# A change to a kernel

A Trainium2 kernel in raw Bass. Each change is traced through the code before it is run; then its result is given, and at the end why.

## The inputs

From the reference program:

~~~python
kernel_name = 'mk_sandwich_d2_jaxref_r8_e1aa6a'
~~~

The reference program's inputs, by name, type and shape:

~~~text
L0_attn_x: float32 [2, 1024, 512]
L0_attn_w_q: float32 [512, 512]
L0_attn_w_k: float32 [512, 512]
L0_attn_w_v: float32 [512, 512]
L0_attn_w_o: float32 [512, 512]
L0_ffn_gate_w: int32 [1376, 512]
L0_ffn_gate_s: float32 [1376, 1]
L0_ffn_up_w: int32 [1376, 512]
L0_ffn_up_s: float32 [1376, 1]
L0_ffn_down_w: int32 [512, 1376]
L0_ffn_down_s: float32 [512, 1]
L1_attn_Wqkv: float32 [512, 544]
L1_attn_Wo: float32 [512, 512]
L1_ffn_W: float32 [512, 512]
L1_ffn_b: float32 [512]
L1_ffn_A: float32 [8, 512, 16]
L1_ffn_B: float32 [8, 16, 512]
L1_ffn_p_scores: float32 [8]
~~~

## The kernel

This version passes the check below. Parts that the changes do not touch are left out, as marked.

~~~python
import itertools
from contextlib import ExitStack
import numpy as np
import concourse.bass as bass
from concourse import mybir
F32 = mybir.dt.float32
F32R = mybir.dt.float32r
BF16 = mybir.dt.bfloat16
I32 = mybir.dt.int32
ALU = mybir.AluOpType
ACT = mybir.ActivationFunctionType
AX = mybir.AxisListType
P = 128
BATCH, SEQ, D = 2, 1024, 512
TOK = BATCH * SEQ
NT = TOK // P
DC = D // P
BLK = 512
NB = TOK // BLK
TB = BLK // P
HEADS, HD = 32, 16
GH = 4
NG = HEADS // GH
ITS = BATCH * NG
HALF = 512
KT = SEQ // P
QT = HALF // P
SCALE = HD ** -0.5
FF = 1376
FT = -(-FF // P)
FLAST = FF - (FT - 1) * P
LN_EPS = 1e-5
ER = 128
# ... lines 34 to 41 left out
GS = GH // SIDES
# ... lines 43 to 55 left out
    if causal:
        out = [out.pop(-1 if n % 2 else 0) for n in range(len(out))]
    return out
def split_product(pe, out, left, right, start, stop):
    pe.matmul(out, left[0], right[0], start=start, stop=False)
# ... lines 61 to 74 stand in the diff
        self.stats = sb(f"stats{tag}", [P, TB, 6], F32)
        self.mv = sb(f"mv{tag}", [P, TB, 2], F32)
        self.rstd = sb(f"rstd{tag}", [P, TB], F32)
        self.tp = ps(f"tp{tag}", [P, 2, DC, P], F32)
        self.loaded = sems("x_loaded")
        self.summed, self.meaned, self.padded, self.rooted, self.inverted, self.normed = (
            sems(n) for n in ("ln_stats", "ln_mean", "ln_var_eps", "ln_root", "ln_rstd", "ln_out"))
        self.turned, self.high_out, self.ready = sems("xn_turned"), sems("xhT_ready"), sems("xT_ready")
    def arrived(self, nb):
        return self.loaded, 16 * (nb + 1)
    def parts(self, nb, c, cols=slice(0, BLK)):
        b = nb % self.buffers
        return self.high[:, b, c, cols], self.low[:, b, c, cols]
def load_block(sp, n, x, nb, free=None):
    if nb:
        sp.wait_ge(n.loaded, 16 * nb)
    if free:
        sp.wait_ge(*free)
    sp.dma_start(n.block(nb), x[BLK * nb:BLK * (nb + 1), :].rearrange("(t p) d -> p t d", p=P)
                 ).then_inc(n.loaded, 16)
def norm_stats(dve, n, nb):
    dve.wait_ge(*n.arrived(nb))
    for i in range(TB):
        dve.bn_stats(n.stats[:, i, :], n.block(nb)[:, i, :]).then_inc(n.summed, 1)
    dve.wait_ge(n.summed, TB * (nb + 1))
    for i in range(TB):
        dve.bn_aggr(n.mv[:, i, :], n.stats[:, i, :]).then_inc(n.meaned, 1)
    dve.wait_ge(n.meaned, TB * (nb + 1))
    dve.tensor_scalar(n.mv[:, :, 1], n.mv[:, :, 1], LN_EPS, None, ALU.add).then_inc(n.padded, 1)
def norm_apply(dve, n, nb):
    dve.wait_ge(n.rooted, nb + 1)
    dve.reciprocal(n.rstd[:, :], n.rstd[:, :]).then_inc(n.inverted, 1)
    dve.wait_ge(n.inverted, nb + 1)
    if nb:
        dve.wait_ge(n.turned, TB * nb)
    for i in range(TB):
        dve.tensor_scalar(n.xn[:, i, :], n.block(nb)[:, i, :], n.mv[:, i, 0:1], n.rstd[:, i:i + 1],
                          ALU.subtract, ALU.mult).then_inc(n.normed, 1)
def norm_vector(dve, n, nb):
    norm_stats(dve, n, nb)
    norm_apply(dve, n, nb)
# ... lines 116 to 142 stand in the diff
        self.raw, self.high, self.low, self.order = {}, {}, {}, list(aps)
        self.aps = aps
        self.chunks = {k: ap.shape[0] // P for k, ap in aps.items()}
        self.loaded = {k: sems(f"{k}_loaded") for k in aps}
        self.high_out, self.ready = sems("weights_high"), sems("weights_ready")
        for k, ap in aps.items():
            shape = [P, ap.shape[0] // P, ap.shape[1]]
            self.raw[k] = (raws or sb)(f"{k}_raw{tag}", shape, F32)
            self.high[k], self.low[k] = (sb(f"{k}_{x}{tag}", shape, F32R) for x in ("high", "low"))
    def load(self, sp):
        for k, ap in self.aps.items():
            sp.dma_start(self.raw[k][:, :, :], ap.rearrange("(c p) e -> p c e", p=P)).then_inc(self.loaded[k], 16)
# ... lines 155 to 159 left out
    def split_high(self, act, keys):
        for k in keys:
            act.wait_ge(self.loaded[k], 16)
            for c in range(self.chunks[k]):
                act.activation(self.high[k][:, c, :], self.raw[k][:, c, :], ACT.Copy).then_inc(self.high_out, 1)
    def split_low(self, dve, keys):
        for k in keys:
            for c in range(self.chunks[k]):
                dve.wait_ge(self.high_out, self.count(k) - self.chunks[k] + c + 1)
                dve.tensor_tensor(self.low[k][:, c, :], self.raw[k][:, c, :], self.high[k][:, c, :].bitcast(F32),
                                  ALU.subtract).then_inc(self.ready, 1)
    def split_piece(self, pool, i):
        k = self.order[0]
        pool.wait_ge(self.loaded[k], 16 * (i + 1))
        pool.tensor_copy(self.high[k][:, i, :], self.raw[k][:, i, :]).then_inc(self.high_out, 1)
        pool.wait_ge(self.high_out, i + 1)
        pool.tensor_tensor(self.low[k][:, i, :], self.raw[k][:, i, :], self.high[k][:, i, :].bitcast(F32),
                           ALU.subtract).then_inc(self.ready, 1)
# ... lines 178 to 184 left out
def store_block(sp, r, n, out, nb):
    sp.wait_ge(r.added, TB * (nb + 1))
    if nb:
        sp.wait_ge(r.stored, 16 * nb)
    sp.dma_start(out[BLK * nb:BLK * (nb + 1), :].rearrange("(t p) d -> p t d", p=P), n.block(nb)
                 ).then_inc(r.stored, 16)
def store_last(sp, r, n, out):
    nb = NB - 1
    sp.wait_ge(r.stored, 16 * nb)
    for i in range(TB):
        sp.wait_ge(r.added, TB * nb + i + 1)
        sp.dma_start(out[BLK * nb + P * i:BLK * nb + P * (i + 1), :], n.block(nb)[:, i, :]).then_inc(r.stored, 16)
    sp.wait_ge(r.stored, 16 * (nb + TB))
class BlockResidual:
    def __init__(self, sb, sems, tag, buffers=1):
        self.y = sb(f"y{tag}", [P, buffers, TB, D], F32)
        self.stats = sb(f"ystats{tag}", [P, TB, 6], F32)
        self.mv = sb(f"ymv{tag}", [P, TB, 2], F32)
        self.rstd = sb(f"yrstd{tag}", [P, TB], F32)
        self.buffers = buffers
        self.summed, self.meaned, self.padded, self.rooted, self.inverted, self.normed, self.added = (
            sems(n) for n in ("y_stats", "y_mean", "y_var_eps", "y_root", "y_rstd", "y_normed", "x_added"))
        self.stored = sems("x_stored")
# ... lines 208 to 221 left out
def block_residual_apply(dve, r, nb):
# ... lines 223 to 225 left out
    for i in range(TB):
        dve.tensor_scalar(r.tile(nb, i), r.tile(nb, i), r.mv[:, i, 0:1], r.rstd[:, i:i + 1],
                          ALU.subtract, ALU.mult).then_inc(r.normed, 1)
def block_residual_add(pool, r, n, nb):
    pool.wait_ge(*n.arrived(nb))
    for i in range(TB):
        pool.wait_ge(r.normed, TB * nb + i + 1)
        x = n.block(nb)[:, i, :]
# ... lines 234 to 247 stand in the diff
        self.vrows = slice(first_v[2], P)
        self.vwide = first_v[3] if self.turned_v else D
        self.vout = late(f"vout{tag}", [P, TB, self.vwide // 2 if self.turned_v else D], F32)
        self.vt = late(f"vt{tag}", [P, BLK], F32) if self.turned_v else None
        self.w = Weights(weights, sems, tag, w_aps, raws)
        self.made, self.vt_out = sems("product_made"), sems("v_rows_ready")
        self.hi_out, self.low_out, self.v_out = sems("part0_ready"), sems("parts_ready"), sems("v_ready")
        self.stored = [sems(f"stored{i}") for i in range(3)]
    def stores(self, u, nb):
        return self.stored[u % 3], 16 * (nb * (self.n_out // 3) + u // 3 + 1)
    def stored_block(self, engine, nb):
# ... lines 259 to 264 stand in the diff
            return self.low_out, nb * self.ns + self.splits.index(u) + 1
        return self.v_out, nb * self.nv + self.vs.index(u) + 1
    def bank_free(self, u, nb):
        ring = 6 if nb < NB - 1 else self.LAST
        if u >= ring:
            return self.taken(u - ring, nb)
        return self.taken(self.n_out + u - ring, nb - 1) if nb else None
    def others_left(self, pe):
        pe.wait_ge(self.n.ready, TB * NB)
# ... lines 274 to 278 left out
    def store(self, sp, nb, u):
        o = self.outputs[u]
        sp.wait_ge(*self.taken(u, nb))
        if u in self.splits:
            s = self.splits.index(u)
            src = self.parts[o[3]:o[3] + o[4], s, :, :].bitcast(F32)
        else:
            s = self.vs.index(u)
            src = self.vout[:, :, :] if o[4] else self.vout[:, s, :].rearrange("p (g c) -> p g c", g=NG)
        if nb or u >= 3:
            sp.wait_ge(*(self.stores(u - 3, nb) if u >= 3 else self.stores(self.n_out + u - 3, nb - 1)))
        sp.dma_start(o[-1](nb, s), src).then_inc(self.stored[u % 3], 16)
    def copy(self, act, nb, u):
        o, bank = self.outputs[u], self.banks[:, self.bank(u, nb), :]
        act.wait_ge(self.made, nb * self.n_out + u + 1)
        if nb:
            act.wait_ge(*self.stores(u, nb - 1))
        if self.turned_v and u == 0:
            if nb:
                act.wait_ge(self.made, nb * self.n_out)
            act.activation(self.vt[self.vrows, :], bank[self.vrows, :], ACT.Copy).then_inc(self.vt_out, 1)
        if u in self.splits:
            rows = slice(o[3], o[3] + o[4])
            act.activation(self.parts[rows, self.splits.index(u), 0, :], bank[rows, :], ACT.Copy,
                           scale=o[5]).then_inc(self.hi_out, 1)
        elif o[4]:
            act.activation(self.vout[:, :, :], bank[:, 0:TB * self.vwide].rearrange(
                "p (t c) -> p t c", t=TB)[:, :, self.vwide // 2:], ACT.Copy).then_inc(self.v_out, 1)
        else:
            act.activation(self.vout[:, self.vs.index(u), :], bank[:, :], ACT.Copy).then_inc(self.v_out, 1)
    def low(self, dve, nb, s):
        u = self.splits[s]
        o = self.outputs[u]
        rows = slice(o[3], o[3] + o[4])
        dve.wait_ge(self.hi_out, nb * self.ns + s + 1)
        dve.scalar_tensor_tensor(out=self.parts[rows, s, 1, :], in0=self.banks[rows, self.bank(u, nb), :], scalar=o[5],
                                 in1=self.parts[rows, s, 0, :].bitcast(F32), op0=ALU.mult, op1=ALU.subtract
                                 ).then_inc(self.low_out, 1)
    def piece(self, pe, nb, u, c):
        o, bank, n, w = self.outputs[u], self.banks[:, self.bank(u, nb), :], self.n, self.w
        if c == 0:
            if nb == 0:
                pe.wait_ge(w.ready, w.count(o[1]))
# ... lines 322 to 328 left out
        if o[4] and u in self.vs:
            ins = pe.transpose(bank[:, c * self.vwide:(c + 1) * self.vwide], self.vt[self.vrows, c * P:(c + 1) * P],
                               self.ident[self.vrows, self.vrows])
        elif u in self.splits:
            ins = split_product(pe, bank, w.parts(o[1], c, slice(o[2], o[2] + P)), n.parts(nb, c), c == 0, c == DC - 1)
        else:
            t = self.vs.index(u)
            ins = split_product(pe, bank, n.parts(nb, c, slice(t * P, (t + 1) * P)),
                                w.parts(o[1], c, slice(o[2], o[2] + o[3])), c == 0, c == DC - 1)
        if c == DC - 1:
            ins.then_inc(self.made, 1)
# ... lines 340 to 352 stand in the diff
            for u in range(self.n_out):
# ... lines 354 to 393 stand in the diff
    top = MAIN + bias_rows
    rows = top + SHIFT
    kh = 1 if causal else GS
    vh = 1 if causal else GH
    ring, n_st = 3, 3
    qst = fixed_sb(f"q_stack{tag}", [P, 3, 2, GS, HALF], F32R)
# ... lines 400 to 425 left out
    TURNS = 2 * ITS
    UNITS = GH * QT
# ... lines 428 to 437 left out
        before = []
# ... lines 439 to 442 left out
    before, units_at = plan_units()
    slot_of, slot_before = [], []
    holder, at = {}, 0
    for n, (t, qt, h) in enumerate(units):
        wide = 2 if key_width(t % 2, qt) > HALF else 1
        at += at % wide
        banks = [(at + j) % 4 for j in range(wide)]
# ... lines 450 to 456 left out
    def step_order(i):
        _, _, _, first, diagonal = steps[i]
# ... lines 459 to 482 left out
    def heads_of(i):
        last = ("mask", 1) if steps[i][4] else ("key",)
# ... lines 485 to 492 left out
    tiles_at, last = quiet + 1, TURNS - 1
# ... lines 494 to 498 left out
    def plan_ahead():
        order, given = [], 0
# ... lines 501 to 519 left out
    def place(t):
        it, half = divmod(t, 2)
        at = slice(SIDE * (it % 2), SIDE * (it % 2) + SIDE)
        cols = slice(SEQ * (it // NG) + HALF * half, SEQ * (it // NG) + HALF * half + HALF)
# ... lines 524 to 526 left out
    with nc.Block() as block:
# ... lines 528 to 538 left out
        def _(sp):
# ... lines 540 to 556 left out
            def fetch(t):
                at, _, _, slot = place(t)
# ... lines 559 to 575 left out
            def spread_inverse(t):
                at, _, _, slot = place(t)
# ... lines 578 to 646 left out
        def _(pool):
# ... lines 648 to 657 left out
            def divide(t):
                _, chunk, cols, slot = place(t)
# ... lines 660 to 716 left out
        def _(act):
            def take_max(t):
# ... lines 719 to 722 left out
                turned = st_ps[0:UNITS, n % n_st, 0:P]
                act.activation(mparts[:, 0, :], turned, ACT.Copy, scale=-1.0).then_inc(m_high, 1)
                act.activation(mrow[:, :], turned, ACT.Copy, scale=-1.0).then_inc(st_used, 1)
            def exps(i):
                first = steps[i][3]
                order = heads_of(i)
# ... lines 729 to 765 left out
        def _(dve):
# ... lines 767 to 833 left out
        def _(pe):
            def row_scores(n, part):
# ... lines 836 to 843 left out
                ins = pe.matmul(s_ps[:, slot_of[n] + part, 0:b - a], qst[at, it % 3, half, h % GS, qt * P:(qt + 1) * P],
# ... lines 845 to 847 left out
            def key_scores(i, h):
# ... lines 849 to 853 left out
                ins = pe.matmul(st_ps[:, n % n_st, first:HALF], kst[at, it % 3, h % kh, kt * P:(kt + 1) * P],
# ... lines 855 to 857 left out
            def mask_keys(i, h, a):
# ... lines 859 to 861 left out
                ins = pe.matmul(st_ps[:, n % n_st, first:first + wide], halves[at, a, :], masks[at, a, 0:wide],
# ... lines 863 to 872 left out
            def values(i, a, b):
                it, half, kt, first, _ = steps[i]
# ... lines 875 to 881 left out
                for h in range(GH):
                    ins = pe.matmul(o_ps[32 * h:32 * h + 32, a:b], vone[:, it % 2, kt, h % vh, :],
# ... lines 884 to 886 left out
            def value_parts(i):
                it, half, kt, first, _ = steps[i]
# ... lines 889 to 909 left out
            for i, (it, half, kt, *_) in enumerate(steps):
# ... lines 911 to 916 left out
                order = step_order(i)
# ... lines 918 to 949 left out
class Output:
    SLOTS = NT // 2
    def __init__(self, sb, load_sb, rest_sb, sems, tag, x, wo_ap, power, first):
        self.x, self.power, self.first = x, power, first
        self.on = sb(f"on{tag}", [P, DC, TOK], F32)
        self.w = Weights(load_sb, sems, tag, {"wo": wo_ap})
        self.xt = load_sb(f"xt{tag}", [P, self.SLOTS, D], F32)
        self.xu = rest_sb(f"xu{tag}", [P, self.SLOTS, D], F32)
        self.onh = sb(f"onhT{tag}", [P, 3, DC, P], F32R)
        self.onl = sb(f"onlT{tag}", [P, 3, DC, P], F32R)
        self.stats = sb(f"ystats{tag}", [P, 4, 6], F32)
        self.mv = sb(f"ymv{tag}", [P, 4, 2], F32)
        self.rstd = sb(f"yrstd{tag}", [P, 4], F32)
        self.shift = sb(f"yshift{tag}", [P, 4], F32)
        self.yn = sb(f"yn{tag}", [P, 2, D], F32)
        self.x_first, self.x_loaded, self.x_last, self.high_out, self.ready, self.made = (sems(n) for n in (
            "x_first_loaded", "x_loaded", "x_last_loaded", "ohT_ready", "oT_ready", "y_made"))
        self.summed, self.meaned, self.padded, self.rooted, self.shifted, self.normed, self.added = (sems(n) for n in (
            "y_stats", "y_mean", "y_var_eps", "y_rstd", "y_shift", "y_normed", "x_added"))
# ... lines 969 to 977 left out
    def load(self, engine, t):
        if t:
            engine.wait_ge(*self.x_in(t - 1))
        engine.dma_start(self.tile(t), self.x[P * t:P * (t + 1), :]).then_inc(self.x_first, 16)
    def load_rest(self, engine):
        for nb, landed in ((NB // 2, self.x_loaded), (NB // 2 + 1, self.x_last)):
            engine.dma_start(self.block(nb), self.x[BLK * nb:BLK * (nb + 1), :].rearrange("(t p) d -> p t d", p=P)
                             ).then_inc(landed, 16)
    def tile_piece(self, pe, t, c, y_ps):
# ... lines 987 to 992 left out
        ins = split_product(pe, y_ps[:, t % 4, :], (self.onh[:, t % 3, c, :], self.onl[:, t % 3, c, :]),
                            self.w.parts("wo", c, slice(0, D)), c == 0, c == DC - 1)
        if c == DC - 1:
            ins.then_inc(self.made, 1)
# ... lines 997 to 1003 left out
    def tile_low(self, dve, t):
# ... lines 1005 to 1007 left out
        dve.tensor_tensor(self.onl[:, t % 3, :, :], self.on[:, :, t * P:(t + 1) * P],
                          self.onh[:, t % 3, :, :].bitcast(F32), ALU.subtract).then_inc(self.ready, 1)
    def tile_stats(self, dve, t, y_ps):
# ... lines 1011 to 1013 left out
        if t >= 4:
            dve.wait_ge(self.normed, t - 3)
# ... lines 1016 to 1018 left out
    def tile_norm(self, dve, t, y_ps):
# ... lines 1020 to 1022 left out
        dve.tensor_scalar(self.yn[:, t % 2, :], y_ps[:, t % 4, :], self.mv[:, t % 4, 0:1],
                          self.rstd[:, t % 4:t % 4 + 1], ALU.subtract, ALU.mult).then_inc(self.normed, 1)
# ... lines 1025 to 1028 left out
    def tile_scale(self, act, t, y_ps):
        act.wait_ge(self.shifted, t - self.first + 1)
        act.wait_ge(self.added, t - 1)
        act.activation(self.yn[:, t % 2, :], y_ps[:, t % 4, :], ACT.Identity, bias=self.shift[:, t % 4:t % 4 + 1],
                       scale=self.rstd[:, t % 4:t % 4 + 1]).then_inc(self.normed, 1)
    def tile_root(self, pool, t):
        pool.wait_ge(self.padded, t + 1)
        if t >= 4:
            pool.wait_ge(self.normed, t - 3)
        pool.tensor_tensor(self.rstd[:, t % 4:t % 4 + 1], self.mv[:, t % 4, 1:2], self.power[:, 0:1], ALU.pow
                           ).then_inc(self.rooted, 1)
    def tile_add(self, pool, t):
        pool.wait_ge(self.normed, t + 1)
# ... lines 1042 to 1044 left out
class Follower:
# ... lines 1046 to 1065 left out
    def norm_tiles(self, act, tiles, out):
        n = self.n
        act.wait_ge(n.inverted, 1)
        for i in tiles:
            act.activation(n.xn[:, i, :], out.tile(i), ACT.Identity, bias=self.shift[:, i:i + 1],
                           scale=n.rstd[:, i:i + 1]).then_inc(n.normed, 1)
# ... lines 1072 to 1086 left out
    def scalar_tile(self, act, t, out):
        if t in (6, 7):
            self.norm_tiles(act, range(2 * t - 12, 2 * t - 10), out)
        if t in (8, 10):
            norm_high(act, self.n, 0, range(t - 8, t - 6))
        if t in self.weights_at:
            self.weights_high(act, self.weights_at.index(t))
    def tensor_tile(self, pe, t):
        if t in (7, 9):
            norm_turn(pe, self.n, self.ident, 0, range(t - 7, t - 5))
# ... lines 1097 to 1104 stand in the diff
        self.n.arrived = lambda nb: (out.added, TB * (nb + 1)) if nb < 2 else (self.n.loaded, 16 * (nb - 1))
        self.shift = slack_sb(f"shift{tag}", [P, TB], F32)
        self.r = BlockResidual(fixed_sb, sems, tag)
        self.y_ps, self.g_ps, self.u_ps = banks[:, 0:TB, :], banks[:, 6, :], banks[:, 7, :]
        self.frows = [P] * (FT - 1) + [FLAST]
        self.scales = []
        for name, shape, ap in (("sg", [P, FT], gate_s), ("su", [P, FT], up_s), ("ds", [P, D], down_s)):
# ... lines 1112 to 1119 left out
        for sb, j0, j1, cols in ((fixed_sb, 0, 2, P), (weights_sb, 2, 8, P), (late_sb, 8, 10, P), (late_sb, 10, 11, FLAST)):
            t = sb(f"wgu{j0}{tag}", [P, j1 - j0, 2, 2, DC, cols], F32R)
            self.gate_up.update({j: (t, j - j0) for j in range(j0, j1)})
        for sb, j0, j1 in ((fixed_sb, 0, 1), (turn_sb, 1, 7), (rest_sb, 7, 11)):
# ... lines 1124 to 1126 left out
        self.kept = sems("x_kept")
        (self.g_made, self.u_made, self.silu_out, self.h_out, self.hh_out, self.hl_out, self.y_made, self.y_scaled,
         self.tile_made) = (sems(k) for k in ("gate", "up", "silu_ready", "h_ready", "h_high", "h_low", "y_made",
                                              "y_scaled", "y_tile_made"))
        self.landed = [sems(f"w_landed{i}") for i in range(4)]
        self.pieces, self.piece_of = [], {}
        def gate_up_piece(j0, j1):
            cols = slice(j0 * P, min(j1 * P, FF))
# ... lines 1135 to 1150 left out
            down_piece(j - 1, j + 1)
        gate_up_piece(10, FT)
        down_piece(9, 10)
        down_piece(10, FT)
        self.ahead = ((0, 1), (2, 3), (4,))
# ... lines 1156 to 1161 stand in the diff
        slot = i % 4
        room = self.land[0:rows, slot, :] if slot < 2 else self.r.y[0:rows, 0, 2 * slot - 4:2 * slot - 2, :].rearrange(
            "p a c -> p (a c)").bitcast(I32)
        return room[:, 0:middle * cols].rearrange("p (m c) -> p m c", m=middle)
    def landed_piece(self, i):
# ... lines 1167 to 1172 left out
    def high(self, act, which):
# ... lines 1174 to 1176 left out
    def low(self, dve, which):
        for i in which:
            dve.wait_ge(self.w_high, i + 1)
            dve.tensor_tensor(self.pieces[i][3], self.landed_piece(i), self.pieces[i][2].bitcast(F32),
                              ALU.subtract).then_inc(self.w_low, 1)
# ... lines 1182 to 1190 left out
    def keep(self, pool, nb, out):
        pool.wait_ge(out.added, TB * (nb + 1))
        if nb > 2:
            pool.wait_ge(self.kept, 16 * (nb - 2))
        pool.dma_start(self.x[BLK * nb:BLK * (nb + 1), :].rearrange("(t p) d -> p t d", p=P), out.block(nb)
                       ).then_inc(self.kept, 16)
# ... lines 1197 to 1203 left out
    def sync(self, sp, out):
# ... lines 1205 to 1207 left out
        for nb in range(NB - 1):
            store_block(sp, r, n, self.x_out, nb)
            if nb + 2 < NB:
                sp.wait_ge(self.kept, 16 * (nb + 1))
                if nb:
                    sp.wait_ge(n.loaded, 16 * nb)
# ... lines 1214 to 1220 stand in the diff
            block_residual_add(pool, self.r, self.n, nb)
    def scalar(self, act, out):
        n, r = self.n, self.r
        act.wait_ge(self.s_loaded, 16 * 3)
        for nb in range(NB):
            for j, k in enumerate(self.frows):
                c = nb * FT + j
                act.wait_ge(self.g_made, c + 1)
                if c:
                    act.wait_ge(self.h_out, c)
                act.activation(self.silu[0:k, :], self.g_ps[0:k, :], ACT.Silu, scale=self.sg[0:k, j:j + 1]
                               ).then_inc(self.silu_out, 1)
                act.wait_ge(self.h_out, c + 1)
                if c >= 2:
# ... lines 1235 to 1237 left out
                    else:
                        act.wait_ge(self.y_made, (FT - 1) * old_nb + old_j + 1)
                act.activation(self.hh[0:k, c % 2, :], self.h[0:k, :], ACT.Copy).then_inc(self.hh_out, 1)
                if nb == 0 and j == 0:
                    act.wait_ge(out.made, NT)
                    act.wait_ge(out.added, NT)
                if nb == 0 and j == 5:
                    act.wait_ge(self.kept, 16 * 2)
                if nb == 0:
# ... lines 1247 to 1257 stand in the diff
        for nb in range(NB):
            for j, k in enumerate(self.frows):
                c = nb * FT + j
                dve.wait_ge(self.u_made, c + 1)
                dve.wait_ge(self.silu_out, c + 1)
                if c:
                    dve.wait_ge(self.hl_out, c)
                dve.scalar_tensor_tensor(out=self.h[0:k, :], in0=self.u_ps[0:k, :], scalar=self.su[0:k, j:j + 1],
                                         in1=self.silu[0:k, :], op0=ALU.mult, op1=ALU.mult).then_inc(self.h_out, 1)
                dve.wait_ge(self.hh_out, c + 1)
                dve.tensor_tensor(self.hl[0:k, c % 2, :], self.h[0:k, :], self.hh[0:k, c % 2, :].bitcast(F32),
                                  ALU.subtract).then_inc(self.hl_out, 1)
                if nb == 0:
                    self.low(dve, self.during.get(j, ()))
                if nb and j == 1:
# ... lines 1273 to 1284 stand in the diff
                dve.wait_ge(self.tile_made, TB * nb + i + 1)
                dve.tensor_tensor(r.tile(nb, i), self.y_ps[:, i, :], self.ds[:, :], ALU.mult).then_inc(self.y_scaled, 1)
# ... lines 1287 to 1292 stand in the diff
            k, c = self.frows[j], nb * FT + j
            t, a = self.down[j]
            if nb == 0:
                pe.wait_ge(self.w_low, self.piece_of["d", j])
            pe.wait_ge(self.hl_out, c + 1)
            if nb and j == 0:
                pe.wait_ge(self.y_scaled, TB * nb)
            if nb == 0 and j == 0:
                pe.wait_ge(out.normed, NT)
            for i in range(TB):
                cols = slice(i * P, (i + 1) * P)
                ins = split_product(pe, self.y_ps[:, i, :], (self.hh[0:k, c % 2, cols], self.hl[0:k, c % 2, cols]),
                                    (t[0:k, a, 0, :], t[0:k, a, 1, :]), j == 0, j == FT - 1)
                if j == FT - 1:
                    ins.then_inc(self.tile_made, 1)
            if j < FT - 1:
                ins.then_inc(self.y_made, 1)
        for nb in range(NB):
            pe.wait_ge(n.ready, TB * (nb + 1))
            for j, k in enumerate(self.frows):
                c = nb * FT + j
                t, a = self.gate_up[j]
                for g, bank, old, made in ((0, self.g_ps, self.silu_out, self.g_made), (1, self.u_ps, self.h_out, self.u_made)):
                    if c:
                        pe.wait_ge(old, c)
                    if nb == 0:
                        pe.wait_ge(self.w_low, self.piece_of["gu", j])
                    for d in range(DC):
# ... lines 1321 to 1333 stand in the diff
                 ident, w_ap, b_ap, a_ap, bm_ap, p_ap):
        self.x_out, self.ident = x_out, ident
        tp = banks[:, 4:6, :].rearrange("p b (c q) -> p b c q", c=DC)
        self.n = Norm(fixed_sb, lambda *_: tp, sems, tag, x=out.block, small_sb=slack_sb)
# ... lines 1338 to 1345 left out
        self.r = BlockResidual(late_sb, sems, tag, buffers=2)
# ... lines 1347 to 1354 left out
        (self.c_loaded, self.u_made, self.u_scaled, self.uh_out, self.u_out, self.z_made, self.m_made, self.z_out,
         self.m_out) = (sems(k) for k in ("bias_loaded", "u_made", "u_scaled", "uh_ready", "uT_ready", "z_made", "m_made",
# ... lines 1357 to 1367 left out
    def sync_first(self, sp, out):
        sp.wait_ge(out.w.ready, out.w.total)
# ... lines 1370 to 1372 left out
        for nb in range(NB - 1):
# ... lines 1374 to 1376 left out
        for nb in range(NB):
            block_residual_add(pool, self.r, self.n, nb)
    def scalar(self, act, out):
# ... lines 1380 to 1382 left out
        for nb in range(NB):
            act.wait_ge(self.u_made, nb + 1)
# ... lines 1385 to 1439 left out
        for nb in range(NB):
# ... lines 1441 to 1466 left out
    def tensor(self, pe, out):
        n, w = self.n, self.w
        for nb in range(NB):
            pe.wait_ge(n.ready, TB * (nb + 1))
            if nb:
                pe.wait_ge(self.u_scaled, nb)
            else:
                pe.wait_ge(w.ready, w.count("a"))
            for c in range(DC):
                ins = split_product(pe, self.u_ps[:, :], w.parts("a", c, slice(0, ER)), n.parts(nb, c),
                                    c == 0, c == DC - 1)
            ins.then_inc(self.u_made, 1)
            if nb == 0:
                pe.wait_ge(w.ready, w.count("bm"))
                pe.wait_ge(out.normed, NT)
            for i in range(TB):
                t = TB * nb + i
                cols = slice(i * P, (i + 1) * P)
                if t >= 2:
                    pe.wait_ge(self.z_out, t - 1)
                for c in range(DC):
                    ins = split_product(pe, self.z_ps[:, t % 2, :], n.parts(nb, c, cols),
                                        w.parts("w", c, slice(0, D)), c == 0, c == DC - 1)
                ins.then_inc(self.z_made, 1)
# ... lines 1491 to 1493 left out
                split_product(pe, self.m_ps[:, t % 2, :], (self.uh[:, nb % 2, cols], self.ul[:, nb % 2, cols]),
                              w.parts("bm", 0, slice(0, D)), True, True).then_inc(self.m_made, 1)
                if i in (1, 2) and nb < NB - 1:
                    norm_turn(pe, n, self.ident, nb + 1, range(2 * i - 2, 2 * i))
def build(nc, x, w_q, w_k, w_v, w_o, gate_w, gate_s, up_w, up_s, down_w, down_s, wqkv, wo1, w1, b1, a1, bm1,
          p1, ident_in, ramp_in, halves_in, masks_in, power_in, fixed_k, bias_q_in, out):
    with ExitStack() as whole:
        xs = [x] + [nc.dram_tensor(f"x{k}", (TOK, D), F32, kind="Internal").ap() for k in range(1, 3)] + [out]
        ident = whole.enter_context(nc.sbuf_tensor("ident", [P, P], F32))
        halves = whole.enter_context(nc.sbuf_tensor("halves", [P, 2, P], BF16))
        masks = whole.enter_context(nc.sbuf_tensor("masks", [P, 2, P], BF16))
        power = whole.enter_context(nc.sbuf_tensor("power", [P, TB], F32))
        turns = [nc.dram_tensor(f"turns{l}", (2 * ITS, GH, 2, HD, HALF), F32, kind="Internal").ap() for l in range(2)]
        inverses = [nc.dram_tensor(f"inverses{l}", (2 * ITS, GH, HALF), F32, kind="Internal").ap() for l in range(2)]
        q_parts = [nc.dram_tensor(f"q_parts{l}", (2, ITS, GH * HD, SEQ), F32, kind="Internal").ap() for l in range(2)]
        k_parts = [nc.dram_tensor("k_parts0", (2, ITS, GH * HD, SEQ), F32, kind="Internal").ap(),
                   nc.dram_tensor("k_parts1", (2, BATCH, HD, SEQ), F32, kind="Internal").ap()]
        bias_copy = nc.dram_tensor("bias_copy", (NG, SIDES, ALIBI, 2, GS * HALF), F32, kind="Internal").ap()
        v_rows = [nc.dram_tensor("v_rows0", (ITS, P, KT, GH * HD), F32, kind="Internal").ap(),
                  nc.dram_tensor("v_rows1", (BATCH, P, KT, HD), F32, kind="Internal").ap()]
# ... lines 1514 to 1531 left out
        def phase():
# ... lines 1533 to 1535 left out
            def sb(name, shape, dt):
                return ctx.enter_context(nc.sbuf_tensor(name, shape, dt))
            def ps(name, shape, dt):
                return ctx.enter_context(nc.psum_tensor(name, shape, dt))
            def sems(name):
                mine.append(nc.alloc_semaphore(f"{name}_{number}"))
# ... lines 1542 to 1546 left out
            return ctx, sb, ps, sems
        out0 = [("split", "q", j * P, 0, P, SCALE, store_parts(q_parts[0], j)) for j in range(DC)]
# ... lines 1549 to 1551 left out
        out1 = [("split", "qkv", kv, P - 2 * HD, HD, 1.0, store_k1)]
        out1 += [("split", "qkv", j * P, 0, P, SCALE, store_parts(q_parts[1], j)) for j in range(DC)]
        out1 += [("v", "qkv", P - 2 * HD, 2 * HD, True, store_v1)]
        copied = [(bias_copy.rearrange("g u r f t -> (g u r f) t"), bias_q_in)]
        def memory(at):
            def sb(name, shape, dt):
                t = nc.alloc_sbuf_tensor_at(name, shape, dt, offset=sb.end)
                sb.end += -(-int(np.prod(shape[1:])) * (2 if dt == BF16 else 4) // 32) * 32
# ... lines 1560 to 1565 stand in the diff
                v = q_parts[layer].rearrange("c i (u j d) (f t) -> c i u d f j t", u=SIDES, d=HD, f=2)
                return v[c, it, u]
            def heads_k(c, it, u):
                if layer:
                    return k_parts[1][c, one(it // NG)].rearrange("b d (j t) -> (b d) j t", j=1)
                v = k_parts[0].rearrange("c i (u j d) t -> c i u d j t", u=SIDES, d=HD)
                return v[c, one(it), u].rearrange("i d j t -> (i d) j t")
            def v_of(it):
                return v_rows[layer][one(it // NG if layer else it)].rearrange("i p k c -> (i p) k c")
            def bias_q(it, u):
                return bias_copy[it % NG, u].rearrange("r f (j t) -> r f j t", j=GS)
            ctx, sb, ps, sems = phase()
# ... lines 1578 to 1595 stand in the diff
                ramp = nc.alloc_sbuf_tensor_at(f"ramp{tag}", [P, SEQ], F32, offset=nc.sbuf_usable_end // 32 * 32 - 4 * SEQ) if layer else None
                consts = [(ramp[:, :], ramp_in)] if layer else [(ident[:, :], ident_in), (halves[:, :, :], halves_in),
                                                                (masks[:, :, :], masks_in), (power[:, :], power_in)]
# ... lines 1599 to 1605 stand in the diff
                                                 late_at, early_at + 4 * NT // 2 * D)):
                    assert region.end <= end, (region.end, end)
                attention(nc, fixed_sb, steps_sb, turn_sb, named(tag), tag, banks, layer == 1, proj, heads_q, heads_k, v_of,
                          out_stage, following, turns[layer], inverses[layer], ident, ramp, halves, masks, fixed_k, bias_q,
                          consts, () if layer else copied)
def shape_constants():
# ... lines 1612 to 1614 left out
    def parts(a):
        high = rounded(a)
        return [high, rounded(a.astype(np.float32) - high)]
    later = np.arange(P)[None, :] > np.arange(P)[:, None]
# ... lines 1619 to 1663 left out
~~~

## The check

Each version is built for the chip and then run in the instruction-level simulator with its race detector on. The run must end, and the outputs must be finite and agree with the reference within bounds. A version can fail by a data race, a semaphore race, a deadlock, NaN or inf, wrong values, a read of memory that it has not written, or a refusal by the build. The simulator fills memory that was never written with NaN and refuses most reads of bytes that still belong to an earlier tile.

## Change 1, to the kernel above

~~~diff
--- before.py
+++ after.py
@@ -61,14 +61,15 @@
     pe.matmul(out, left[0], right[1], start=False, stop=False)
     return pe.matmul(out, left[1], right[0], start=False, stop=stop)
 class Norm:
-    def __init__(self, sb, ps, sems, tag, buffers=2, blocks=2, x=None, xn_sb=None, small_sb=None):
+    def __init__(self, sb, ps, sems, tag, buffers=2, blocks=2, x=None, xn_sb=None, small_sb=None,
+                 high_sb=None):
         if x is None:
             self.x = sb(f"x{tag}", [P, blocks, TB, D], F32)
             self.block = lambda nb: self.x[:, nb % blocks, :, :]
         else:
             self.block = x
         self.xn = (xn_sb or sb)(f"xn{tag}", [P, TB, D], F32)
-        self.high = sb(f"xhT{tag}", [P, buffers, DC, BLK], F32R)
+        self.high = (high_sb or sb)(f"xhT{tag}", [P, buffers, DC, BLK], F32R)
         self.low = sb(f"xlT{tag}", [P, buffers, DC, BLK], F32R)
         self.buffers = buffers
         sb = small_sb or sb
@@ -116,27 +117,30 @@
 def norm_root(act, n, nb):
     act.wait_ge(n.padded, nb + 1)
     act.activation(n.rstd[:, :], n.mv[:, :, 1], ACT.Sqrt).then_inc(n.rooted, 1)
-def norm_turn(pe, n, ident, nb, tiles=range(TB)):
+def norm_turn(pe, n, ident, nb, tiles=range(TB), tp=None):
+    tp = n.tp if tp is None else tp
     for i in tiles:
         t = TB * nb + i
         pe.wait_ge(n.normed, t + 1)
         if t >= 2:
             pe.wait_ge(n.ready, t - 1)
         for c in range(DC):
-            ins = pe.transpose(n.tp[:, i % 2, c, :], n.xn[:, i, c * P:(c + 1) * P], ident[:, :])
+            ins = pe.transpose(tp[:, i % 2, c, :], n.xn[:, i, c * P:(c + 1) * P], ident[:, :])
         ins.then_inc(n.turned, 1)
-def norm_high(act, n, nb, tiles=range(TB)):
+def norm_high(act, n, nb, tiles=range(TB), tp=None):
+    tp = n.tp if tp is None else tp
     for i in tiles:
         t = TB * nb + i
         act.wait_ge(n.turned, t + 1)
-        act.activation(n.high[:, nb % n.buffers, :, i * P:(i + 1) * P], n.tp[:, i % 2, :, :],
+        act.activation(n.high[:, nb % n.buffers, :, i * P:(i + 1) * P], tp[:, i % 2, :, :],
                        ACT.Copy).then_inc(n.high_out, 1)
-def norm_low(dve, n, nb, tiles=range(TB)):
+def norm_low(dve, n, nb, tiles=range(TB), tp=None):
+    tp = n.tp if tp is None else tp
     for i in tiles:
         t = TB * nb + i
         dve.wait_ge(n.high_out, t + 1)
         cols = slice(i * P, (i + 1) * P)
-        dve.tensor_tensor(n.low[:, nb % n.buffers, :, cols], n.tp[:, i % 2, :, :],
+        dve.tensor_tensor(n.low[:, nb % n.buffers, :, cols], tp[:, i % 2, :, :],
                           n.high[:, nb % n.buffers, :, cols].bitcast(F32), ALU.subtract).then_inc(n.ready, 1)
 class Weights:
     def __init__(self, sb, sems, tag, aps, raws=None):
@@ -234,14 +238,16 @@
         pool.tensor_tensor(x, x, r.tile(nb, i), ALU.add).then_inc(r.added, 1)
 class Project:
     LAST = 3
-    def __init__(self, weights, early, late, sems, tag, banks, raws, x, ident, w_aps, outputs):
+    def __init__(self, weights, early, late, sems, tag, banks, raws, x, ident, w_aps, outputs, high_sb=None, xn_sb=None):
         self.x, self.ident, self.outputs, self.banks = x, ident, outputs, banks
         self.n_out = len(outputs)
         self.splits = [u for u, o in enumerate(outputs) if o[0] == "split"]
         self.vs = [u for u, o in enumerate(outputs) if o[0] == "v"]
         self.ns, self.nv = len(self.splits), len(self.vs)
         assert self.splits == list(range(self.ns)) and self.vs and self.n_out % 3 == 0
-        self.n = Norm(early, lambda *_: banks[:, 0:2, :].rearrange("p b (c q) -> p b c q", c=DC), sems, tag)
+        self.n = Norm(early, lambda *_: banks[:, 0:2, :].rearrange("p b (c q) -> p b c q", c=DC), sems, tag,
+                      high_sb=high_sb, xn_sb=xn_sb)
+        self.head = high_sb is not None
         self.parts = late(f"parts{tag}", [P, self.ns, 2, BLK], F32R)
         first_v = outputs[self.vs[0]]
         self.turned_v = first_v[4]
@@ -259,6 +265,8 @@
         for u in range(self.n_out - 3, self.n_out):
             engine.wait_ge(*self.stores(u, nb))
     def bank(self, u, nb):
+        if self.head and nb == 0:
+            return 2 + (u + 2) % 6
         return 2 + u % 6 if nb < NB - 1 else 8 - self.LAST + u % self.LAST
     def taken(self, u, nb):
         if u in self.splits:
@@ -340,13 +348,37 @@
     def product(self, pe, nb, u):
         for c in range(DC):
             self.piece(pe, nb, u, c)
+    def sync_block(self, sp, nb):
+        if nb + 2 < NB:
+            load_block(sp, self.n, self.x, nb + 2, (self.n.normed, TB * (nb + 1)))
+    def scalar_block(self, act, nb):
+        norm_root(act, self.n, nb + 1)
+        for u in range(0, 4):
+            self.copy(act, nb, u)
+        norm_high(act, self.n, nb + 1)
+        for u in range(4, self.n_out):
+            self.copy(act, nb, u)
+    def vector_block(self, dve, nb):
+        norm_vector(dve, self.n, nb + 1)
+        for s in range(0, 4):
+            self.low(dve, nb, s)
+        norm_low(dve, self.n, nb + 1)
+        for s in range(4, self.ns):
+            self.low(dve, nb, s)
+    def tensor_block(self, pe, nb):
+        pe.wait_ge(self.n.ready, TB * (nb + 1))
+        for u in range(0, 4):
+            self.product(pe, nb, u)
+        norm_turn(pe, self.n, self.ident, nb + 1)
+        for u in range(4, self.n_out):
+            self.product(pe, nb, u)
     def sync(self, sp, load_more):
-        load_block(sp, self.n, self.x, 0)
-        self.w.load(sp)
-        load_block(sp, self.n, self.x, 1)
-        for nb in range(NB - 1):
-            if nb + 2 < NB:
-                load_block(sp, self.n, self.x, nb + 2, (self.n.normed, TB * (nb + 1)))
+        if not self.head:
+            load_block(sp, self.n, self.x, 0)
+            self.w.load(sp)
+            load_block(sp, self.n, self.x, 1)
+        for nb in range(1 if self.head else 0, NB - 1):
+            self.sync_block(sp, nb)
             if nb == NB // BATCH:
                 self.stored_block(sp, nb - 1)
                 load_more()
@@ -354,40 +386,27 @@
                 self.store(sp, nb, u)
     def scalar(self, act):
         n, w = self.n, self.w
-        norm_root(act, n, 0)
-        w.split_high(act, w.order[:1])
-        norm_high(act, n, 0)
-        w.split_high(act, w.order[1:])
-        for nb in range(NB - 1):
-            norm_root(act, n, nb + 1)
-            for u in range(0, 4):
-                self.copy(act, nb, u)
-            norm_high(act, n, nb + 1)
-            for u in range(4, self.n_out):
-                self.copy(act, nb, u)
+        if not self.head:
+            norm_root(act, n, 0)
+            w.split_high(act, w.order[:1])
+            norm_high(act, n, 0)
+            w.split_high(act, w.order[1:])
+        for nb in range(1 if self.head else 0, NB - 1):
+            self.scalar_block(act, nb)
     def vector(self, dve):
         n, w = self.n, self.w
-        norm_vector(dve, n, 0)
-        w.split_low(dve, w.order[:1])
-        norm_low(dve, n, 0)
-        w.split_low(dve, w.order[1:])
-        for nb in range(NB - 1):
-            norm_vector(dve, n, nb + 1)
-            for s in range(0, 4):
-                self.low(dve, nb, s)
-            norm_low(dve, n, nb + 1)
-            for s in range(4, self.ns):
-                self.low(dve, nb, s)
+        if not self.head:
+            norm_vector(dve, n, 0)
+            w.split_low(dve, w.order[:1])
+            norm_low(dve, n, 0)
+            w.split_low(dve, w.order[1:])
+        for nb in range(1 if self.head else 0, NB - 1):
+            self.vector_block(dve, nb)
     def tensor(self, pe):
-        n = self.n
-        norm_turn(pe, n, self.ident, 0)
-        for nb in range(NB - 1):
-            pe.wait_ge(n.ready, TB * (nb + 1))
-            for u in range(0, 4):
-                self.product(pe, nb, u)
-            norm_turn(pe, n, self.ident, nb + 1)
-            for u in range(4, self.n_out):
-                self.product(pe, nb, u)
+        if not self.head:
+            norm_turn(pe, self.n, self.ident, 0)
+        for nb in range(1 if self.head else 0, NB - 1):
+            self.tensor_block(pe, nb)
 def attention(nc, fixed_sb, step_sb, turn_sb, sems, tag, banks, causal, proj, qparts, kparts, vrows, out, nxt, turns,
               inverses, ident, ramp, halves, masks, fixed_k, bias_q, constants, copies):
     bias_rows = ALIBI if causal else 0
@@ -1097,8 +1116,8 @@
 class Gated(Follower):
     weights_at = 9, 11, 13
     def __init__(self, probs_sb, fixed_sb, slack_sb, turn_sb, late_sb, weights_sb, rest_sb, sems, tag, banks, out, x, x_out,
-                 ident, gate_w, gate_s, up_w, up_s, down_w, down_s):
-        self.x, self.x_out, self.ident = x, x_out, ident
+                 ident, gate_w, gate_s, up_w, up_s, down_w, down_s, then):
+        self.x, self.x_out, self.ident, self.then = x, x_out, ident, then
         tp = banks[:, 4:6, :].rearrange("p b (c q) -> p b c q", c=DC)
         self.n = Norm(fixed_sb, lambda *_: tp, sems, tag, buffers=1, x=lambda nb: out.block(nb % 2), xn_sb=probs_sb,
                       small_sb=slack_sb)
@@ -1156,6 +1175,8 @@
         self.during = {0: (5, 6), 1: (7, 8), 2: (9, 10), 3: (11, 12), 4: (13, 14), 5: (15, 16), 6: (17, 18), 7: (19,),
                        8: (20,)}
         assert len(self.pieces) == 21
+    def later(self, nb):
+        return (self.n, nb + 1) if nb < NB - 1 else (self.then.n, 0)
     def landing(self, i):
         src, columns, high, _ = self.pieces[i]
         rows, middle, cols = src.shape
@@ -1214,7 +1235,19 @@
                 sp.wait_ge(r.stored, 16 * (nb + 1))
                 sp.dma_start(n.block(nb + 2), self.x[BLK * (nb + 2):BLK * (nb + 3), :].rearrange("(t p) d -> p t d", p=P)
                              ).then_inc(n.loaded, 16)
+        then, last = self.then, NB - 1
+        sp.wait_ge(self.y_made, (FT - 1) * last + 3)
+        sp.wait_ge(r.stored, 16)
+        load_block(sp, then.n, then.x, 0)
+        sp.wait_ge(self.u_made, FT * last + 6)
+        then.w.load(sp)
+        sp.wait_ge(self.y_made, (FT - 1) * last + 5)
+        sp.wait_ge(r.stored, 16 * 2)
+        load_block(sp, then.n, then.x, 1)
         store_last(sp, r, n, self.x_out)
+        then.sync_block(sp, 0)
+        for u in range(then.n_out):
+            then.store(sp, 0, u)
     def gpsimd(self, pool, out):
         self.keep(pool, 3, out)
         for nb in range(NB):
@@ -1247,11 +1280,13 @@
                     self.high(act, self.during.get(j, ()))
                 if nb and j == 1:
                     block_residual_root(act, r, nb - 1)
-                if nb < NB - 1 and j == 6:
-                    norm_root(act, n, nb + 1)
-            if nb < NB - 1:
-                norm_high(act, n, nb + 1)
+                if j == (6 if nb < NB - 1 else 8):
+                    norm_root(act, *self.later(nb))
+            if nb == NB - 1:
+                self.then.w.split_high(act, self.then.w.order)
+            norm_high(act, *self.later(nb), tp=n.tp)
         block_residual_root(act, r, NB - 1)
+        self.then.scalar_block(act, 0)
     def vector(self, dve, out):
         n, r = self.n, self.r
         dve.wait_ge(self.s_loaded, 16 * 3)
@@ -1273,12 +1308,14 @@
                     block_residual_stats(dve, r, nb - 1, lambda i: None)
                 if nb and j == 2:
                     block_residual_apply(dve, r, nb - 1)
-                if nb < NB - 1 and j == 6:
-                    norm_stats(dve, n, nb + 1)
-                if nb < NB - 1 and j == 8:
-                    norm_apply(dve, n, nb + 1)
-            if nb < NB - 1:
-                norm_low(dve, n, nb + 1)
+                if j == (6 if nb < NB - 1 else 8):
+                    norm_stats(dve, *self.later(nb))
+                if j == (8 if nb < NB - 1 else 9):
+                    dve.wait_ge(n.turned, TB * (nb + 1))
+                    norm_apply(dve, *self.later(nb))
+            if nb == NB - 1:
+                self.then.w.split_low(dve, self.then.w.order)
+            norm_low(dve, *self.later(nb), tp=n.tp)
             if nb:
                 dve.wait_ge(r.added, TB * nb)
             for i in range(TB):
@@ -1287,6 +1324,7 @@
             dve.wait_ge(self.y_scaled, TB * (nb + 1))
         block_residual_stats(dve, r, NB - 1, lambda i: None)
         block_residual_apply(dve, r, NB - 1)
+        self.then.vector_block(dve, 0)
     def tensor(self, pe, out):
         n = self.n
         def down(nb, j):
@@ -1321,13 +1359,23 @@
                         ins = split_product(pe, bank[0:k, :], (t[:, a, g, 0, d, 0:k], t[:, a, g, 1, d, 0:k]),
                                             n.parts(nb, d), d == 0, d == DC - 1)
                     ins.then_inc(made, 1)
-                if j == FT - 1 and nb < NB - 1:
-                    norm_turn(pe, n, self.ident, nb + 1, range(0, 2))
+                if j == FT - 1:
+                    norm_turn(pe, self.later(nb)[0], self.ident, self.later(nb)[1], range(0, 2), n.tp)
                 if j:
                     down(nb, j - 1)
-            if nb < NB - 1:
-                norm_turn(pe, n, self.ident, nb + 1, range(2, TB))
+            norm_turn(pe, self.later(nb)[0], self.ident, self.later(nb)[1], range(2, TB), n.tp)
             down(nb, FT - 1)
+        pe.wait_ge(n.ready, TB * NB)
+        pe.wait_ge(self.silu_out, FT * NB)
+        pe.wait_ge(self.h_out, FT * NB)
+        then = self.then
+        pe.wait_ge(then.n.ready, TB)
+        for u in range(0, 4):
+            then.product(pe, 0, u)
+        pe.wait_ge(self.y_scaled, TB * NB)
+        norm_turn(pe, then.n, self.ident, 1)
+        for u in range(4, then.n_out):
+            then.product(pe, 0, u)
 class Adapter(Follower):
     weights_at = 11, 13, 14
     def __init__(self, probs_sb, fixed_sb, slack_sb, turn_sb, late_sb, weights_sb, rest_sb, sems, tag, banks, out, x, x_out,
@@ -1560,6 +1608,19 @@
                 return t
             sb.end = at
             return sb
+        def kept(name):
+            return nc.alloc_semaphore(f"{name}_F")
+        base = -(-nc.sbuf_base // 32) * 32
+        banks = whole.enter_context(nc.psum_tensor("banks", [P, 8, HALF], F32))
+        weights_at, late_at, early_at, fixed_at = (base + k for k in (0, 49408, 90368, 147968))
+        assert fixed_at + 61600 <= nc.sbuf_usable_end
+        turn_at = early_at + 3 * GH * HALF * 4
+        slack_at = fixed_at - 8416
+        later, tokens = memory(weights_at), memory(turn_at)
+        highs = memory(early_at)
+        proj1 = Project(later, tokens, memory(late_at), kept, "F", banks, later, xs[2], ident, {"qkv": wqkv}, out1,
+                        high_sb=highs, xn_sb=highs)
+        assert highs.end <= turn_at and tokens.end <= fixed_at and later.end <= late_at
         for layer in range(2):
             tag = "BG"[layer]
             def heads_q(c, it, u):
@@ -1578,18 +1639,11 @@
             with ctx:
                 def named(letter):
                     return lambda name: sems(f"{name}_{letter}")
-                base = -(-nc.sbuf_base // 32) * 32
-                banks = ps(f"banks{tag}", [P, 8, HALF], F32)
-                weights_at, late_at, early_at, fixed_at = (base + k for k in (0, 49408, 90368, 147968))
-                assert fixed_at + 61600 <= nc.sbuf_usable_end
                 fixed_sb = memory(fixed_at)
                 raws, steps_sb = memory(fixed_at), memory(early_at)
-                turn_at = early_at + 3 * GH * HALF * 4
-                slack_at = fixed_at - 8416
                 turn_sb = memory(turn_at)
-                weights = ({"q": w_q, "k": w_k, "v": w_v}, {"qkv": wqkv})[layer]
-                proj = Project(memory(weights_at), memory(early_at), memory(late_at), named("AF"[layer]), "AF"[layer], banks, raws,
-                               xs[2 * layer], ident, weights, (out0, out1)[layer])
+                proj = proj1 if layer else Project(memory(weights_at), memory(early_at), memory(late_at), named("A"), "A", banks,
+                                                   raws, xs[0], ident, {"q": w_q, "k": w_k, "v": w_v}, out0)
                 probs_sb = memory(early_at)
                 out_stage = Output(memory(weights_at), memory(late_at), probs_sb, named("CH"[layer]), "CH"[layer], xs[2 * layer],
                                    (w_o, wo1)[layer], power, TILES_AHEAD)
@@ -1599,7 +1653,7 @@
                 regions = [probs_sb] + [memory(at) for at in (fixed_at, slack_at, turn_at, late_at, weights_at, early_at)]
                 if layer == 0:
                     following = Gated(*regions, named("D"), "D", banks, out_stage, xs[1], xs[2], ident, gate_w, gate_s, up_w,
-                                      up_s, down_w, down_s)
+                                      up_s, down_w, down_s, proj1)
                 else:
                     following = Adapter(*regions, named("I"), "I", banks, out_stage, None, xs[3], ident, w1, b1, a1, bm1, p1)
                 for region, end in zip(regions, (turn_at, nc.sbuf_usable_end, fixed_at, slack_at, early_at - 4 * NT // 2 * D,
~~~

### Trace

**1. The diff, hunk by hunk.**
- `Norm` gains `high_sb`; `xhT` may come from another allocator than `xlT`.
- `norm_turn`, `norm_high` and `norm_low` take an optional PSUM view `tp`.
- `Project` takes `high_sb` and `xn_sb`, sets `head`, and `bank` gives block 0 other banks.
- The per-block loop bodies become `sync_block`, `scalar_block`, `vector_block` and `tensor_block`. With `head`, the loops start at block 1 and the opening is skipped.
- `Gated` gets `then` (the second projection) and `later(nb)`. Its sync, scalar, vector and tensor queues now run the opening and block 0 of that projection.
- `build` makes one `banks` tensor and fixed offsets, and creates `proj1` with `later` (weights_at), `tokens` (turn_at) and `highs` (early_at).

**2. Sizes of the new regions.** Offsets are bytes per partition from `base`.
- `turn_at` is 90368 + 3*4*512*4 = 114944, and `slack_at` is 147968 - 8416 = 139552.
- `tokens` takes x 2*4*512*4 = 16384, `xlT` 16384, stats 96, mv 32 and rstd 32, ending at 147872, below 147968.
- `highs` takes xn 8192 and `xhT` 16384, ending at 90368 + 24576 = 114944. That equals `turn_at`, so `assert highs.end <= turn_at` holds with nothing to spare.

**3. Which Gated data lies under `tokens`?** The down weights j = 1..6 come from `turn_sb`, at two parts of 512 fp32 = 4096 bytes each, so they fill turn_at+0..24576.
- x block 0 covers j = 1, 2. The load waits for `self.y_made, (FT - 1) * last + 3` = 33, which is down(3,2) finished.
- x block 1 covers j = 3, 4 and waits for 35, down(3,4).
- `xlT` buffer 0 covers +16384..24576, j = 5, 6. It is written after `turned`, whose transpose is issued behind down(3,8). The Trainium skill's page on TensorE says that matmuls start and complete in program order.
- Buffer 1 runs from 139520 into the slack region. It is written after `pe.wait_ge(self.y_scaled, TB * NB)` and the transposes of block 1.

The waits match this layout. The slack tensors under `tokens.stats` are in left-out lines.

**4. PSUM.** With 6 outputs, block 0 uses banks 4, 5, 6, 7, 2, 3. `y_ps` is banks 0-3, Gated's `tp` is 4-5, and gate and up are 6 and 7.
- Products 0-3 run after `pe.wait_ge(self.silu_out, FT * NB)`, `h_out` 44 and `then.n.ready` 4, so banks 4-7 are drained.
- Banks 0-3 are reused only after `y_scaled` 16.

Would block 1 collide? `bank(0,1)` is 2, held in block 0 by output 4, while `bank_free` names output 0. Block 0 runs inside the Gated phase and block 1 in the next attention call with its own `with nc.Block() as block:`, so the phase boundary separates them, and the mismatch does not bite.

**5. Turn order.** For nb = 3, `later` returns `(then.n, 0)`. `norm_turn` at j = 10 needs `then.n.normed` 1 and 2, from `norm_apply` at j = 9. DVE's j = 9 needs `u_made` 43, issued earlier by PE. The last two tiles need `then.n.ready` 1 and 2, after the qkv split on ACT and DVE. The weight load waits for `u_made` 39. No cycle shows here.

**6. Which Gated data lies under `highs`?** `(rest_sb, 7, 11)` takes the down weights j = 7..10 from the last region, `memory(early_at)`. Four times 4096 fills early_at+0..16384, exactly the end `early_at + 4 * NT // 2 * D`. Gated's own xn comes from `probs_sb` behind the 16384-byte `xu`, at +16384..24576.

The allocation order inside `Norm` is `self.xn = (xn_sb or sb)(...)` first and `self.high = (high_sb or sb)(...)` second, and both use `highs`. So:
- then.xn is at +0..8192, over down weights 7 and 8.
- `xhT` buffer 0 is at +8192..16384, over 9 and 10.
- `xhT` buffer 1 is at +16384..24576, over Gated's xn.

The added wait `dve.wait_ge(n.turned, TB * (nb + 1))` guards Gated's xn, which then.xn does not touch.

**7. Is then.xn ordered behind down(3,8)?** PE at j = 9 issues gate and up (9), increments `u_made` to 43, then issues `down(nb, 8)`. DVE at j = 9 waits for `u_made` 43 and `silu_out`, writes h, waits for `hh_out` 43, writes hl, waits for `n.turned` 16 (met a block earlier) and `then.n.rooted` 1, and runs four `tensor_scalar` writes.
- `hh_out` 43 stands behind ACT's wait for the down that last used slot c % 2, c - 2 = 40, which is down(3,7).
- That covers weights 7 at +0..4096. Nothing names down(3,8).
- Tiles 2 and 3 write +4096..8192, the weights that down(3,8) streams as `t[0:k, a, 0, :]` and `t[0:k, a, 1, :]`.

`y_made` for j = 8 is awaited by neither DVE nor the producer of `rooted`, whose ACT `norm_root` stands at j = 8. The write and the read are unordered.

**8. `xhT` buffer 0.** ACT's `norm_high(act, then.n, 0)` waits only for `then.n.turned` i+1. Tile 0 writes 128 columns in each of four 2048-byte chunks, so it touches both weights 9 and weights 10.
- PE's order is turn tiles 0-1, `down(3, 9)`, turn tiles 2-3, `down(3, 10)`. down(3,9) is unordered with the tile 0 write.
- Turn tile 2 needs `then.n.ready` 1, which follows that write, so down(3,10) reads overwritten weights on every schedule. That alone would make this version wrong.

Do the left-out lines 1124-1126 change this? `t[0:k, a, 0, :]` and the region bound leave 4 x 4096 bytes from +0. A reversed order of j would only put weights 9 and 10 under xn.

**9. Weighing.** The deadlock and bank questions close. The region under `highs` does not: then.xn lands on down weights still to be read, and the high parts on the last two. The j = 9 normalisation against down(3,8) is met first, followed by `norm_high` against down(3,9). The corrupted down(3,10) comes later. The race detector should stop the run on unordered SBUF accesses in the last Gated block.

Verdict before the run: it fails with a data race (chance of passing: 4 in 100).

### Result

The version failed with a data race.

~~~text
RaceCondition: Single-core race (core 0)
WRITE(xnF_50) without proper synchronization with prior op READ(wd7D_118) which is PE instruction #6428, but this WRITE is only synchronized with PE instructions through #6416.
Prior Instruction I-15759 :  PE Matmult out=[dt.float32@banks_set+1536:[[4096, 128], [1, 512]]] in=[dt.float32r@wd7D_118_set+1024:[[4096, 128], [1, 512]], dt.float32r@hlD_110_set+896:[[1024, 128], [1, 128]]] start_tensor_calc=False stop_tensor_calc=False tile_size=(128, 128) tile_position=(0, 0)  update:S[y_made_D_1]++1
Current Instruction I-6969 : DVE TensorScalarPtr out=[dt.float32@xnF_50_set+1024:[[2048, 128], [1, 512]]] in=[dt.float32@xF_49_set+1024:[[4096, 128], [1, 512]], dt.float32@mvF_54_set+4:[[8, 128], [1, 1]], dt.float32@rstdF_55_set+2:[[4, 128], [1, 1]]] op0=AluOpType.subtract reverse0=False op1=AluOpType.mult reverse1=False apply_transpose=False is_tensor_scalar_addr=False is_scalar_tensor_tensor=False is_tensor_tensor_scan=False negate_second_output=False  update:S[ln_out_F]++1
~~~

## Trying a fix

Steps 6 and 7 found it: DVE's write at `xnF` element 1024 is tile 2, at byte +4096, where `wd7D` element 1024 begins `down(3, 8)`'s weights. Steps 6 and 8 also condemn `xhT` over weights 9 and 10. Exchange the regions: `xhT` from +0, `xn` at +16384, over the Gated `xn` that `n.turned` guards.

~~~diff
--- before.py
+++ after.py
@@ -1618,8 +1618,9 @@
         slack_at = fixed_at - 8416
         later, tokens = memory(weights_at), memory(turn_at)
-        highs = memory(early_at)
+        highs, norms = memory(early_at), memory(early_at + 4 * NT // 2 * D)
         proj1 = Project(later, tokens, memory(late_at), kept, "F", banks, later, xs[2], ident, {"qkv": wqkv}, out1,
-                        high_sb=highs, xn_sb=highs)
-        assert highs.end <= turn_at and tokens.end <= fixed_at and later.end <= late_at
+                        high_sb=highs, xn_sb=norms)
+        assert highs.end <= early_at + 4 * NT // 2 * D and norms.end <= turn_at
+        assert tokens.end <= fixed_at and later.end <= late_at
         for layer in range(2):
             tag = "BG"[layer]
~~~

`xhT` buffer 0 now covers weights 7 and 8, and its first write follows a transpose issued behind `down(3, 8)`. Buffer 1 covers weights 9 and 10 and waits for block 1's transposes, behind `down(3, 10)`. The 16384 and 8192 bytes end exactly at `turn_at`. The risk is the next attention phase, whose left-out step tensors share this region, and a fault that the first race hid; both seem less likely than a pass. Chance of passing: 82 in 100.

The patched version passed the check.

The run confirms the exchange: with `xhT` on weights 7 to 10 and `xn` behind them, no race is reported, including in the next attention phase (the patched version was not run on a chip). The patch cures the fault. It adds no wait and gives up no overlap, and the bound on `highs` is tighter. A wait for `y_made` before `norm_apply` would order `xn`, but would still leave `xhT` over weights 9 and 10.

## Why change 1 failed

A write over bytes that another engine still reads needs a wait that covers that read. The rule comes from the message and the code. The DVE's write of `then.xn` tile 2 had no such wait: `hh_out` 43 reaches back only to down(3,7), and `u_made` 43 is incremented by the last matmul before down(3,8). Before the change, the second projection opened in the phase after the Gated one, so no down weight was still to be read.

The Trainium skill's architecture overview says that engines synchronise only through semaphores, so a chip can be harmed too (not run).

The trace in hindsight. The forecast of the failure was right. Step 7 decided it with "Nothing names down(3,8)". Steps 6 and 8 relied on a weight layout partly in left-out lines; the message confirms the place of weight 8. Step 7's wait on c - 2 is also only partly printed, but the message does not rest on it. down(3,8) is 4 tiles of 3 matmuls, #6417 to #6428, so #6416 is the matmul that raises `u_made` to 43. Step 3's doubt about slack tensors was left open by the failure; the patched version keeps that placement and passes. The second fault, `xhT` buffer 0 over weights 9 and 10, stood in the failing version, whose run stopped before it could show. The patched version does not have it.

To carry over. When a change starts a later stage's work inside an earlier one and overlays their buffers, lay out each allocator in call order and check that every first write is ordered, by a wait or through a chain of waits and in-order work, after the last use of the exact bytes beneath it; an assertion on a region's end says nothing about that order.
